# A change to a kernel

A Trainium2 kernel in raw Bass. Each change is traced through the code before it is run; then its result is given, and at the end why.

## The inputs

From the reference program:

~~~python
kernel_name = 'mk_early_fusion_embed_d1_tok_img768_r4_2223f8'
~~~

The reference program's inputs, by name, type and shape:

~~~text
x: float32 [32, 3, 84, 84]
x_txt: int32 [32, 128]
L0_tok_conv_w: float32 [192, 3, 16, 16]
L0_tok_conv_b: float32 [192]
L0_tok_pos_table: float32 [1024, 192]
L0_txt_turns: float32 [50257, 8]
L0_txt_poly_coeffs: float32 [8, 5, 192]
L0_txt_pos_table: float32 [512, 192]
L0_txt_ln_gamma: float32 [192]
L0_txt_ln_beta: float32 [192]
L0_attn_qkv_w: float32 [576, 192]
L0_attn_qkv_b: float32 [576]
L0_attn_proj_w: float32 [192, 192]
L0_attn_proj_b: float32 [192]
L0_ffn_Wg: float32 [3, 192]
L0_ffn_W1: float32 [3, 192, 768]
L0_ffn_b1: float32 [3, 768]
L0_ffn_W2: float32 [3, 768, 192]
L0_ffn_b2: float32 [3, 192]
~~~

## The kernel

This version passes the check below. Parts that the changes do not touch are left out, as marked.

~~~python
from contextlib import ExitStack
import numpy as np
import concourse.bass as bass
from concourse import mybir
ALU = mybir.AluOpType
ACT = mybir.ActivationFunctionType
F32 = mybir.dt.float32
BF16 = mybir.dt.bfloat16
I16 = mybir.dt.int16
I32 = mybir.dt.int32
AX = mybir.AxisListType.X
RMAX = bass.bass_isa.ReduceOp.max
P = 128
B, NI, NT = 32, 25, 128
N = NI + NT
T = B * N
IW = N - 32
ID = 32 - NI
C = 192
CK = (128, 64)
G = B // 4
NTILE = B + G
H, HD = 12, 16
HT = H // 4
RT = H + HT
E, FF = 3, 768
KI = 6
FT = FF // P
BIG = 3.0e38
# ... lines 30 to 32 left out
V_UNIT = 2.0 ** 40
P_UNIT = 2.0 ** 111 / V_UNIT
PARTS = 3
# ... lines 36 to 38 left out
def ds(start, size):
    return bass.ds(start, size)
class Ctx:
# ... lines 42 to 44 left out
    def sb(self, name, shape, dt=F32, stack=None):
        return (stack or self.stack).enter_context(self.nc.sbuf_tensor(name, shape, dt))
    def ps(self, name, shape, dt=F32, stack=None):
        return (stack or self.stack).enter_context(self.nc.psum_tensor(name, shape, dt))
    def sem(self, name):
        return self.stack.enter_context(self.nc.semaphore(name))
def embed(k, m):
    nc, d = k.nc, k.d
    Hres, xnT, ident = m["H"], m["xnT"], m["ident"]
# ... lines 54 to 56 left out
        sb = lambda n, s, t=F32: k.sb(n, s, t, st)
# ... lines 58 to 60 left out
        ids, feat, raw = sb("ids", [P, B], I32), sb("feat", [P, B, 64]), sb("raw", [P, B, 8])
# ... lines 62 to 84 left out
            def _(sp):
                sp.dma_start(ids[:, :], d["ids"]).then_inc(in_ids, 16)
                sp.dma_start(ident[:, :], d["ident"]).then_inc(in_ident, 16)
                for t, n in ((coef, "coef"), (postxt, "postxt"), (gamma, "gamma"), (beta, "beta")):
                    sp.dma_start(t[:, :], d[n]).then_inc(in_emb, 16)
                sp.dma_start(wimg[:, :, :], d["wimg"]).then_inc(in_wimg, 16)
                for i in range(PIECES):
                    cols = slice(i * G * P // PIECES, (i + 1) * G * P // PIECES)
                    sp.dma_start(patches[:, :, cols], d["patches"][:, :, cols]).then_inc(in_patch[i], 16)
                    if i == 0:
                        for t, n in ((posimg, "posimg"), (convb, "convb")):
                            sp.dma_start(t[:, :], d[n]).then_inc(in_conv, 16)
# ... lines 97 to 183 left out
                def collect(g):
                    act.wait_ge(xt_ps, g + 1)
                    for kt in range(2):
                        cols = xnT[0:CK[kt], kt, g * 4 * N:(g + 1) * 4 * N].rearrange("p (v n) -> p v n", n=N)
                        act.activation(cols[:, :, 0:NT], ptext[0:CK[kt], kt, :].rearrange("p (v n) -> p v n", n=P), ACT.Copy)
                        ins = act.activation(cols[:, :, NT:N], pimage[0:CK[kt], kt * P:(kt + 1) * P].rearrange("p (v n) -> p v n", n=32)[:, :, ID:32], ACT.Copy)
                    ins.then_inc(xt_out, 1)
# ... lines 191 to 267 left out
def chained(k, eng):
    def link(ins):
        k.steps_done += 1
        ins.then_inc(k.step_done, 1)
        eng.wait_ge(k.step_done, k.steps_done)
    return link
# ... lines 274 to 282 left out
    xnT, ident, xqT, wqT = m["xnT"], m["ident"], m["xqT"], m["wqT"]
    with ExitStack() as st:
        sb = lambda n, s, t=F32: k.sb(n, s, t, st)
# ... lines 286 to 289 left out
        qx, inv = m["qx"], sb("inv", [P, 2])
        ones, diag, csrow = sb("ones", [P, P]), sb("diag", [P, 2, P]), sb("csrow", [P, C])
        wp16, wpb = sb("wp16", [P, 9, C], I16), sb("wpb", [P, 9, 2 * P], BF16)
        xi = sb("xi", [P, 2, T], I16)
        identb = m["identb"]
        pcs, pw = k.ps("pcs", [P, 512], F32, st), k.ps("pw", [P, 2, 1024], BF16, st)
        in_w, chmm, lns, cs_raw, csd, csps, xr, xred, wready, wps, wcp = (
            k.sem(x) for x in ("in_w", "chmm", "lns", "cs_raw", "csd", "csps", "xr", "xred", "wready", "wps", "wcp"))
        with nc.Block() as block:
            @block.sync
            def _(sp):
                for t, n in ((wc, "wc"), (wp, "wp"), (wd, "wd")):
                    sp.dma_start(t[:, :, :], d[n]).then_inc(in_w, 16)
                sp.dma_start(m["biasp"][:, :], d["biasp"]).then_inc(in_w, 16)
                sp.dma_start(m["biasd"][:, :], d["biasd"]).then_inc(in_w, 16)
                sp.wait_ge(in_w, 80)
            @block.gpsimd
            def _(pool):
                pool.wait_ge(xr, 1)
                pool.partition_all_reduce(mm2[:, :], mm1[:, :], P, RMAX).then_inc(xred, 1)
            @block.scalar
            def _(act):
                act.wait_ge(chmm, 1)
                act.activation(lng[:, :], cs[:, :], ACT.Ln).then_inc(lns, 1)
                act.activation(lnw[:, :], wmax[:, :], ACT.Ln).then_inc(lns, 1)
                act.wait_ge(cs_raw, 1)
                act.activation(cs[:, :], lng[:, :], ACT.Exp).then_inc(lns, 1)
            @block.tensor
            def _(pe):
                pe.wait_ge(csd, 1)
                for kt in range(2):
                    mm = pe.matmul(pcs[:, kt * P:kt * P + CK[kt]], ones[:, :], diag[:, kt, 0:CK[kt]], start=True, stop=True)
                mm.then_inc(csps, 1)
                pe.wait_ge(wready, 1)
                for kt in range(2):
                    pe.wait_ge(wready, 1)
                    for t in range(8):
                        mm = pe.transpose(pw[:, kt, t * P:(t + 1) * P], wpb[:, t, kt * P:kt * P + P], identb[:, :])
                    mm.then_inc(wps, 1)
                pe.wait_ge(wcp, 2)
                for kt in range(2):
                    mm = pe.transpose(pw[:, kt, 0:P], wpb[:, 8, kt * P:kt * P + P], identb[:, :])
                mm.then_inc(wps, 1)
# ... lines 333 to 399 left out
def range_h(k, m):
    nc = k.nc
    xqT, wqT = m["xqT"], m["wqT"]
    NCH, W = 24, T // 24
    with ExitStack() as st:
        sb = lambda n, s, t=F32: k.sb(n, s, t, st)
        top, low = sb("top", [P, 5, NCH]), sb("low", [P, 5, NCH])
        hm, mm1, mm2 = sb("hm", [P, 2, 5]), sb("hm1", [P, 2]), sb("hm2", [P, 2])
        ph = k.ps("ph", [P, 2, 6, 256], F32, st)
        prod, seen, hr, hred = (k.sem(x) for x in ("h_prod", "h_seen", "hr", "hred"))
        with nc.Block() as block:
            @block.tensor
            def _(pe):
                with pe.Fori(0, NCH // 2) as i:
                    for u in range(2):
                        pe.wait_ge(seen, i * 4 + 2 * u + 2)
                        for t in range(5):
                            for kt in range(2):
                                mm = pe.matmul(ph[:, u, t, 0:W], m["wdT"][:, kt, t * P:(t + 1) * P],
                                               xqT[:, kt, ds(i * (2 * W) + u * W, W)], start=(kt == 0), stop=(kt == 1))
                        mm.then_inc(prod, 1)
            @block.gpsimd
            def _(pool):
                pool.wait_ge(hr, 1)
                pool.partition_all_reduce(mm2[:, :], mm1[:, :], P, RMAX).then_inc(hred, 1)
# ... lines 425 to 444 left out
def quant_qkv(k, m):
    nc, d = k.nc, k.d
    xqT, xqI, wqT, qk, vt, vi = (m[x] for x in ("xqT", "xqI", "wqT", "qk", "vt", "vi"))
    NCH, W = B // 2, 2 * N
    with ExitStack() as st:
        sb = lambda n, s, t=F32: k.sb(n, s, t, st)
        qi = sb("qi", [P, 2, 3, W], I16)
        ones, diag, rows, ident = sb("ones_v", [P, P]), sb("diag_v", [P, 2, 3, P]), sb("rows_v", [P, 2, C]), m["ident"]
        vf, v16, unit = sb("vf", [P, 2, 2, C]), sb("v16", [P, 2, 2, C], I16), sb("v_unit", [P, 1])
        pq, pv = k.ps("pq", [P, 2, 3, 512], F32, st), k.ps("pv", [P, 2, 512], F32, st)
        q_prod, q_int, q_done, diag_ok, row_ps, v_prod, v_scaled, v_int, v_done, vrows, unit_set = (
            k.sem(x) for x in ("q_prod", "q_int", "q_done", "diag_ok", "row_ps", "v_prod", "v_scaled", "v_int", "v_done", "vrows", "unit_set"))
# ... lines 457 to 462 left out
        with nc.Block() as block:
# ... lines 464 to 495 left out
            def _(act):
                with act.Fori(0, NCH) as i:
                    for u in range(2):
                        act.wait_ge(q_prod, i * 2 + u + 1)
                        act.wait_ge(q_done, i * 2 + u + 1)
                        for t in range(3):
                            j = 3 * u + t
                            ins = act.activation(qi[:, u, t, :], pq[:, u, t, 0:W], ACT.Identity, scale=m["ap"][:, j:j + 1], bias=m["biasp"][:, j:j + 1])
                        ins.then_inc(q_int, 1)
            @block.vector
            def _(v):
# ... lines 507 to 512 left out
                for j, col in enumerate((m["ap"], m["biasp"])):
                    for t in range(3):
                        ins = v.tensor_scalar(diag[:, j, t, :], ident[:, :], col[:, 6 + t:7 + t], None, ALU.mult)
# ... lines 516 to 524 left out
                both = lambda j: rows[:, j, :].unsqueeze(1).to_broadcast([P, 2, C])
                def q_limit(i, u):
                    v.wait_ge(q_int, i * 2 + u + 3)
                    v.tensor_scalar(qk[:, ds(i * 2, 2), 3 * u:3 * u + 3, :].rearrange("p b t n -> p t b n"),
                                    qi[:, u, :, :].rearrange("p t (b n) -> p t b n", n=N), cap, None, ALU.min).then_inc(q_done, 1)
                def v_scale(z, n):
                    v.wait_ge(v_prod, n + 1)
                    v.tensor_tensor(vf[:, z, :, :], pv[:, z, 0:2 * C].rearrange("p (w c) -> p w c", c=C), both(0), ALU.mult).then_inc(v_scaled, 1)
# ... lines 533 to 554 stand in the diff
        self.kb, self.qb = m["kb"], m["qb"]
        self.loaded = [k.sem(f"{name}_loaded{i}") for i in range(2)]
        self.placed, self.scored = k.sem(name + "_placed"), k.sem(name + "_scored")
# ... lines 558 to 567 left out
    def place(self, pool, n, u):
        self.free(pool, n, u)
        for j in range(4):
            r = slice(32 * j, 32 * j + 32)
            ins = pool.tensor_copy(self.qb[r, u, :, j, :], self.m["qk"][r, n, 0:HT, IW:N])
# ... lines 573 to 577 left out
    def scores_at(self, pe, n, u, i, bank, top=None, pick=None):
# ... lines 579 to 587 left out
def range_scores(k, m):
    NB = RT // 3
    with ExitStack() as st:
        sb = lambda n, s, t=F32: k.sb(n, s, t, st)
        s = Stage(k, m, "rs", True)
        low, copy, spent = sb("score_low", [P, B]), sb("score_copy", [P, 2, RT, N]), sb("score_spent", [P, 2, RT * N], BF16)
        rmax, con, ident, pick = m["rmax"], m["con"], m["ident"], m["pick"]
# ... lines 595 to 598 left out
        vbd, own_ok = m["vbd"], k.sem("pick_own_ok")
# ... lines 600 to 607 left out
        with k.nc.Block() as block:
            @block.gpsimd
            def _(pool):
                pool.memset(m["qb"][:, :, :, :, :], 0.0).then_inc(cleared, 1)
                pool.memset(m["kb"][:, 1, :, :, :], 0.0).then_inc(cleared, 1)
                pool.wait_ge(cleared, 3)
                pairs(pool, lambda n, u: s.place(pool, n, u))
                pool.wait_ge(sr, 1)
                pool.partition_all_reduce(mm2[:, :], mm1[:, :], P, RMAX).then_inc(sred, 1)
            @block.sync
            def _(sp):
                sp.wait_ge(cleared, 3)
                s.load(sp, 0, 0)
                s.load(sp, 1, 1)
                with sp.Fori(1, B // 2) as i:
                    for u in range(2):
                        s.load(sp, i * 2 + u, u)
                for u in range(2):
                    sp.wait_ge(s.scored, (B - 1 + u) * NB)
                    m["at_stage"].load(sp, u, u)
            @block.scalar
            def _(act):
                def body(n, u):
                    for b in range(NB):
# ... lines 632 to 635 left out
                        act.activation(copy[:, u, 3 * b:3 * b + 3, :].rearrange("p w n -> p (w n)"), banks[:, b, 0:3 * N], ACT.Copy).then_inc(kept, 1)
                pairs(act, body)
                act.wait_ge(vbd_zero, 1)
# ... lines 639 to 645 stand in the diff
            @block.tensor
            def _(pe):
                def body(n, half, u):
                    s.ready(pe, n, half, u)
                    for b in range(NB):
                        if not early(n, 1):
                            pe.wait_ge(kept, (n - 1) * NB + b + 1)
                        s.scores_at(pe, n, u, b, banks[:, b, :])
                for u in range(2):
                    body(u, 0, u)
                with pe.Fori(1, B // 2) as i:
                    for u in range(2):
                        body(i * 2 + u, i, u)
            @block.vector
            def _(v):
# ... lines 661 to 712 left out
def attention(k, m):
# ... lines 714 to 718 left out
    with ExitStack() as st:
        sb = lambda n, s, t=F32: k.sb(n, s, t, st)
        s = m["at_stage"]
        vt, vbd, con, identb = (m[x] for x in ("vt", "vbd", "con", "identb"))
        pick, tops, line = m["pick"], m["tops"], m["line"]
        c = lambda i: con[:, i:i + 1]
        below, pw = sb("below", [P, RT, N], BF16), sb("pow2", [P, RT, N], I16)
        dist = oct_ = sb("octave", [P, RT, N], I16)
        ex, top = sb("expo", [P, RT, N]), sb("weight_top", [P, RT, N])
        tot, inv = sb("total", [P, RT]), sb("inv_total", [P, RT])
        step, index = sb("octave_step", [P, P], BF16), sb("p_index", [P, 3])
        topT, row_top = sb("top_rows", [P, B // 2, P], BF16), sb("row_top", [P, 2, P], BF16)
        old = m["vi"].rearrange("p g c -> p (g c)")
# ... lines 732 to 737 stand in the diff
        pT, po = k.ps("at_pT", [P, 2, 1024], BF16, st), k.ps("at_out", [P, 512], F32, st)
        sem = lambda *names: (k.sem("at_" + y) for y in names)
        set_up, top_first, topT_ps, topT_sb, passed = sem("set_up", "top_first", "topT_ps", "topT_sb", "passed")
        evicted, clipped, oct_done, pw_done, rem_done, sq_done = sem("evicted", "clipped", "oct_done", "pw_done", "rem_done", "sq_done")
# ... lines 742 to 747 stand in the diff
        bank = lambda a, b: a[:, 3 * b:3 * b + 3, :].rearrange("p w n -> p (w n)")
        def steps(eng, body):
# ... lines 750 to 760 left out
        def first(n, count):
            return isinstance(n, int) and n < count
# ... lines 763 to 766 left out
        def rows_of(chunk):
            low = 64 * (chunk // 2)
            return topT[low:low + PARTS * RT, chunk % 2 * CHUNK:(chunk % 2 + 1) * CHUNK, :].rearrange("p n q -> p (n q)")
        with k.nc.Block() as block:
            @block.sync
            def _(sp):
                def values(n, u):
# ... lines 774 to 784 stand in the diff
                for u in range(2):
                    row(4 + u, u, 0)
                sp.wait_ge(topT_sb, B // CHUNK)
                with sp.Fori(3, B // 4) as i:
# ... lines 789 to 796 left out
            def _(pe):
# ... lines 798 to 824 left out
                def turn(n, u, which):
                    for g in which:
                        pe.wait_ge(pt_done, n * 2 + min(g, 1) + 1)
                        pe.wait_ge(pi_done, n * 2 + min(g, 1) + 1)
                        slot = (u + g) % 2
                        if first(n, 1) and g < 2:
                            pe.wait_ge(topT_sb, 3 + slot)
                        else:
                            pe.wait_ge(ev_done, n * GROUPS + g - 1)
                        for j in range(6):
                            t = 6 * g + j
                            src = pt[:, t, :] if t < RT else pi[:, 4 * (t - RT):4 * (t - RT) + 4, :].rearrange("p j n -> p (j n)")
                            mm = pe.transpose(pT[:, slot, j * P:(j + 1) * P], src, identb[:, :])
                        mm.then_inc(tr_done, 1)
# ... lines 839 to 855 stand in the diff
                    if now is not None:
                        n, u, half = now
                        scores(n, u, half, range(3, NB))
                    for chunk in chunks_at(i, kk):
# ... lines 860 to 866 left out
                    if nxt is not None:
                        scores(*nxt, (1, 2))
                    if now is not None:
                        remainder(n, u, range(NB))
# ... lines 871 to 877 stand in the diff
            def _(act):
                def keep_tops(chunk):
                    act.wait_ge(topT_ps, chunk + 1)
                    if chunk == 0:
                        act.activation(row_top[0:PARTS * RT, :, :].rearrange("p u q -> p (u q)"), pT[0:PARTS * RT, 0, 0:2 * P], ACT.Copy).then_inc(top_first, 1)
                    act.activation(rows_of(chunk), pT[0:PARTS * RT, chunk % 2, :], ACT.Copy).then_inc(topT_sb, 1)
# ... lines 884 to 900 left out
                def powers(n, u):
                    if not first(n, 1):
                        act.wait_ge(pv_done, n)
                    for g in range(GROUPS):
                        slot = pT[:, (u + g) % 2, :]
# ... lines 906 to 908 left out
                        else:
                            power(ptT[:, :, NT:N], slot[:, 0:3 * P].rearrange("p (h n) -> p h n", n=32)[:, :, ID:32])
                            power(piT[:, :, :], slot[:, 3 * P:6 * P].rearrange("p (t n) -> p t n", n=P)).then_inc(ev_done, 1)
                def lines(n):
                    for h, half in enumerate(halves):
                        act.wait_ge(w_done, n * 2 + h + 1)
                        act.activation(flat(line, half), flat(ex, half), ACT.Identity, scale=0.5, bias=index[:, 2:3]).then_inc(y_done, 1)
                def squares(n, u):
                    if not first(n, 1):
                        act.wait_ge(a_done, n)
                        act.wait_ge(y_done, n * 2)
# ... lines 920 to 934 stand in the diff
                        indices(last[0])
                        powers(last[0], last[1])
                    if mid is not None:
# ... lines 938 to 947 stand in the diff
                v.memset(index[:, 1:2], -128.0 * (INDEX + DEEPEST - 16)).then_inc(set_up, 1)
# ... lines 949 to 954 stand in the diff
                        nf = yf[0]
                    if yb is not None:
                        nb = yb[0]
                        v.wait_ge(pw_done, nb + 1)
                        for t in range(RT):
                            if t % 3 == 0:
                                v.wait_ge(sq_done, nb * NB + t // 3 + 1)
                            ins = v.scalar_tensor_tensor(ex[:, t, :], ex[:, t, :], c(7), pw[:, t, :].bitcast(BF16),
# ... lines 963 to 999 left out
                    if yj is not None:
                        v.wait_ge(pk_done, nj + 1)
                        v.tensor_scalar(pkT[:, :, :].bitcast(I16), pkT[:, :, :].bitcast(I16), float(INDEX + DEEPEST - 16), float(INDEX + DEEPEST - 16),
                                        ALU.max, ALU.subtract).then_inc(pl_done, 1)
                        v.wait_ge(pl_done, nj + 1)
                        v.tensor_scalar(pjT[:, :, :].bitcast(I16), pkT[:, :, :].bitcast(I16), 128.0, None, ALU.mult).then_inc(pj_done, 1)
                    if yb is not None:
                        wait_apart(v, a_done, nb + 1, passed)
                        for h, half in enumerate(halves):
# ... lines 1009 to 1039 stand in the diff
                    pool.wait_ge(red, i + 1)
# ... lines 1041 to 1048 stand in the diff
                for q in range(2):
# ... lines 1050 to 1132 stand in the diff
    with v.Fori(0, groups) as g:
        wait_apart(v, kept, g + 1, passed)
        for w in range(4):
# ... lines 1136 to 1140 left out
        v.tensor_copy(mv[:, ds(g * 4, 4), :], mv4[:, :, :]).then_inc(kept, 1)
    v.wait_ge(kept, groups + 1)
def ffn_inputs(k, m):
    d, Hres, ident = k.d, m["H"], m["ident"]
    xh, xl, w1h, w1l, w2h, w2l, sel, gw, gwi = (m[x] for x in ("xh", "xl", "w1h", "w1l", "w2h", "w2l", "sel", "gw", "gwi"))
    with ExitStack() as st:
        sb = lambda n, s, t=F32: k.sb(n, s, t, st)
# ... lines 1148 to 1151 left out
        sums, sumx, gp, ones = sb("f_sums", [P, 2, 2, B]), sb("f_sum", [P, 2, B]), sb("f_gp", [P, 2, E, B]), sb("f_ones", [P, P])
        lg, mx, tot, hit, one = sb("f_lg", [P, E, B]), sb("f_mx", [P, B]), sb("f_tot", [P, B]), sb("f_hit", [P, 2, B]), sb("f_one", [P, B])
        ptx, pim, pg = k.ps("f_ptx", [P, 2, 512], F32, st), k.ps("f_pim", [P, 2, 512], F32, st), k.ps("f_pg", [P, 512], F32, st)
        loaded, var, rooted, xn_done, xt_ps, xt_hi, xt_out, zeroed, gready, gps, eready, edone = (
            k.sem("f_" + x) for x in ("loaded", "var", "rooted", "xn_done", "xt_ps", "xt_hi", "xt_out", "zeroed", "gready", "gps", "eready", "edone"))
# ... lines 1157 to 1164 left out
            def _(sp):
                sp.dma_start(w1[:, :, :, :], d["w1"]).then_inc(loaded, 16)
                sp.dma_start(w2[:, :, :, :], d["w2"]).then_inc(loaded, 16)
                sp.dma_start(wg[:, :, :], d["wg"]).then_inc(loaded, 16)
                sp.dma_start(m["b2"][:, :, :], d["b2"]).then_inc(loaded, 16)
                sp.dma_start(m["b2c"][:, :, :], d["b2c"]).then_inc(loaded, 16)
            @block.gpsimd
            def _(pool):
                pool.memset(xh[64:P, 1, :], 0.0).then_inc(zeroed, 1)
                pool.memset(xl[64:P, 1, :], 0.0).then_inc(zeroed, 1)
                pool.wait_ge(zeroed, 2)
                pool.memset(xh[64:65, 1, :], 1.0).then_inc(zeroed, 1)
# ... lines 1177 to 1268 left out
    out, Hres = k.d["out"], m["H"]
    xh, xl, w1h, w1l, w2h, w2l, sel, gw, gwi, b2 = (m[x] for x in ("xh", "xl", "w1h", "w1l", "w2h", "w2l", "sel", "gw", "gwi", "b2"))
    with ExitStack() as st:
        sb = lambda n, s, t=F32: k.sb(n, s, t, st)
# ... lines 1273 to 1276 left out
        h_acc, h_act, g_hi, g_split, y_acc, y_bias, y_out, i_bias, i_out, image_out = (
            k.sem("e_" + x) for x in ("h_acc", "h_act", "g_hi", "g_split", "y_acc", "y_bias", "y_out", "i_bias", "i_out", "image_out"))
# ... lines 1279 to 1343 left out
            def _(act):
                act.sem_inc(h_act, 4)
                with act.Fori(0, B // 2) as i:
                    for u in range(2):
                        n = i * 2 + u
                        act.wait_ge(g_room, n + 1)
                        for b in range(2):
                            act.wait_ge(h_acc, n * 2 + b + 1)
                            act.activation(g[:, u, 3 * b:3 * b + 3, :].rearrange("p f n -> p (f n)"), p1[:, u, b, 0:3 * N], ACT.Gelu).then_inc(h_act, 1)
# ... lines 1353 to 1392 left out
def build(nc, d):
    with ExitStack() as stack:
        k = Ctx(nc, stack, d)
        m = {}
        m["H"] = k.sb("Hres", [P, NTILE, C])
        m["ident"] = k.sb("ident", [P, P])
        m["identb"] = k.sb("identb", [P, P], BF16)
# ... lines 1400 to 1403 left out
        m["qkflat"] = k.sb("qk", [P, 6 * T], BF16, att)[:, :]
        m["qk"] = m["qkflat"].rearrange("p (b t n) -> p b t n", b=B, n=N)
        att2 = ExitStack()
        m["rmax"] = k.sb("rmax", [P, B, RT], F32, att2)
        m["vt"], m["vi"] = k.sb("vt", [P, B, 3 * P], BF16, att2), k.sb("vi", [P, G, 3 * P], BF16, att2)
        mid = ExitStack()
        with mid:
# ... lines 1411 to 1413 left out
            m["xnT"] = m["qkflat"][:, 0:4 * T].bitcast(F32).rearrange("p (t n) -> p t n", t=2)
            embed(k, m)
            quant_inputs(k, m)
# ... lines 1417 to 1431 stand in the diff
        m["sel"], m["gw"], m["gwi"], m["b2"], m["b2c"] = k.sb("sel", [P, B], I32), k.sb("gw", [P, B]), k.sb("gwi", [P, G]), k.sb("b2", [P, E, C]), k.sb("b2c", [P, 2, E])
        ffn_inputs(k, m)
        experts(k, m)
def layout(i):
# ... lines 1436 to 1458 left out
    r["wc"] = wc.reshape(2, P, 3 * C).transpose(1, 0, 2)
    wp, bp = np.zeros((3 * H, 32, C), np.float32), np.zeros((3 * H, 32), np.float32)
    wp[:, :HD], bp[:, :HD] = qw.reshape(3 * H, HD, C), qb.reshape(3 * H, HD)
# ... lines 1462 to 1472 stand in the diff
    r["w2"] = f["L0_ffn_W2"].reshape(E, FT, P, C).transpose(2, 0, 1, 3)
    wg = np.zeros((2 * P, E), np.float32)
    wg[:C] = f["L0_ffn_Wg"].T
    r["wg"] = wg.reshape(2, P, E).transpose(1, 0, 2)
    b2 = np.zeros((2 * P, E), np.float32)
# ... lines 1478 to 1492 left out
~~~

## The check

Each version is built for the chip and then run in the instruction-level simulator with its race detector on. The run must end, and the outputs must be finite and agree with the reference within bounds. A version can fail by a data race, a semaphore race, a deadlock, NaN or inf, wrong values, a read of memory that it has not written, or a refusal by the build. The simulator fills memory that was never written with NaN and refuses most reads of bytes that still belong to an earlier tile. The race detector takes semaphore waits and drains, with what follows from them, as order. Queue order serves between TensorE's matmuls and transposes, except in the row-tile case below; on another engine it does not order a compute instruction's write after an earlier compute instruction's read, whatever the distance. It also counts as data races, when nothing orders them, two engines on one PSUM bank and 32-partition quadrant, reads included; two matmuls from different row tiles of one tiling mode into one bank and quadrant; and two Pool instructions in which different Q7 cores both read or both write the same 16 partitions, the cores being counted from each operand's start partition. A wait on an engine's compute instruction covers its earlier compute instructions. Most reads of SBUF or PSUM bytes last written under another tensor's name are refused, padding included.

## Change 1, to the kernel above

~~~diff
--- before.py
+++ after.py
@@ -533,22 +533,22 @@
                 def v_shift(z, n):
                     v.wait_ge(v_scaled, n + 3)
                     v.tensor_tensor(v16[:, z, :, :], vf[:, z, :, :], both(1), ALU.add).then_inc(v_int, 1)
-                def v_limit(z, n, out, scale):
+                def v_limit(z, n, out, scale, pairs):
                     v.wait_ge(v_int, n + 1)
-                    v.tensor_scalar(out.rearrange("p w (h f) -> p (w h) f", f=32)[:, :, 0:HD],
-                                    v16[:, z, :, :].rearrange("p w (h f) -> p (w h) f", f=HD), cap, scale, ALU.min, ALU.mult).then_inc(v_done, 1)
+                    whole = v16[:, z, :, :].rearrange("p w (r q f) -> p (w r) q f", q=2, f=HD) if pairs else v16[:, z, :, :].rearrange("p w (h f) -> p (w h) f", f=HD)
+                    v.tensor_scalar(out, whole, cap, scale, ALU.min, ALU.mult).then_inc(v_done, 1)
                 def body(i, z):
                     q_limit(i, 0)
                     v_scale(z, i)
                     q_limit(i, 1)
                     v_shift(z, i)
-                    v_limit(z, i, vt[:, ds(i * 2, 2), :], V_UNIT)
+                    v_limit(z, i, vt[:, ds(i * 2, 2), :].rearrange("p w (r x f) -> p (w r) x f", x=4, f=HD)[:, :, 0:4:3, :], V_UNIT, True)
                 chunks(v, body)
                 v.wait_ge(unit_set, 4)
                 for g in range(G // 2):
                     v_scale(g % 2, NCH + g)
                     v_shift(g % 2, NCH + g)
-                    v_limit(g % 2, NCH + g, vi[:, 2 * g:2 * g + 2, :], unit[:, 0:1])
+                    v_limit(g % 2, NCH + g, vi[:, 2 * g:2 * g + 2, :].rearrange("p w (h f) -> p (w h) f", f=32)[:, :, 0:HD], unit[:, 0:1], False)
 class Stage:
     def __init__(self, k, m, name, placing):
         self.m, self.placing = m, placing
@@ -639,7 +639,7 @@
                 for c in range(4):
                     for j in range(4):
                         dst = vbd.rearrange("p (g c) t j f -> p g c t j f", c=4)[32 * j:32 * j + 32, :, c, :, j, :]
-                        src = m["vi"].rearrange("p g (t j f) -> p g t j f", j=4, f=32)[32 * c:32 * c + 32, :, :, j, :]
+                        src = m["vi"].rearrange("p g (t j f) -> p g t j f", j=4, f=32)[32 * c:32 * c + 32, :, :, j, 0:HD]
                         act.activation(dst, src, ACT.Copy)
                 act.wait_ge(own_ok, 2)
                 act.activation(pick[:, :, :], own[:, :].unsqueeze(2).to_broadcast([P, RT, N]), ACT.Copy)
@@ -732,6 +732,7 @@
         pt = old[:, 0:RT * P].rearrange("p (t n) -> p t n", n=P)
         vs = old[:, RT * P:RT * P + 6 * P].rearrange("p (u c) -> p u c", u=2)
         piT = old[:, RT * P + 6 * P:RT * P + 9 * P].rearrange("p (t n) -> p t n", n=P)
+        vbs, zero = sb("v_image_row", [P, 2, HT * 4 * HD], BF16), sb("zero_column", [P, 2], BF16)
         pi, ptT = sb("p_image", [P, RT, 32], BF16), sb("pT_text", [P, H, N], BF16)
         pjT, pkT = sb("pT_both", [P, HT, 32], BF16), sb("pT_index", [P, HT, 32], BF16)
         banks, rem = k.ps("at_banks", [P, 3, 512], F32, st), k.ps("at_rem", [P, 2, 512], F32, st)
@@ -742,6 +743,7 @@
         e_done, tot_done, inv_done, w_done, a_done, y_done, i_done = sem("e_done", "tot_done", "inv_done", "w_done", "a_done", "y_done", "i_done")
         pi_done, pt_done, pk_done, pl_done, pj_done, tr_done, ev_done, pv_done, out_done = sem(
             "pi_done", "pt_done", "pk_done", "pl_done", "pj_done", "tr_done", "ev_done", "pv_done", "out_done")
+        pj_loaded = k.sem("pj_loaded")
         vs_in, top_in = ([k.sem(f"at_{x}{u}") for u in range(2)] for x in ("vs_in", "top_in"))
         halves = (slice(0, HALF), slice(HALF, RT))
         flat = lambda a, r: a[:, r, :].rearrange("p w n -> p (w n)")
@@ -774,11 +776,14 @@
                     if not first(n, 2):
                         sp.wait_ge(pv_done, n - 1)
                     sp.dma_start(vs[:, u, :], vt[:, n, :]).then_inc(vs_in[u], 16)
+                    sp.dma_start(vbs[:, u, :], vbd[:, n, :, :, :].rearrange("p t j f -> p (t j f)")).then_inc(vs_in[u], 16)
                 def row(n, u, upper):
                     s.load(sp, n, u)
                     low = 64 * upper
                     sp.dma_start(row_top[0:PARTS * RT, u, :], topT[low:low + PARTS * RT, n - upper * (B // 2), :]).then_inc(top_in[u], 16)
                     values(n - 2, u)
+                for t, x in ((m["pj_raw"], "wproj"), (m["pj_brow"], "projb")):
+                    sp.dma_start(t[:, :, :] if x == "wproj" else t[:, :], k.d[x]).then_inc(pj_loaded, 16)
                 sp.wait_ge(topT_sb, 1)
                 for u in range(2):
                     row(2 + u, u, 0)
@@ -839,17 +844,21 @@
                 def weighted(n, u, half):
                     pe.wait_ge(ev_done, n * GROUPS + GROUPS)
                     pe.wait_ge(pj_done, n + 1)
-                    pe.wait_ge(vs_in[u], half * 16 + 16)
-                    if not first(n, 1):
-                        pe.wait_ge(out_done, n)
+                    pe.wait_ge(vs_in[u], half * 32 + 32)
+                    if u == 0:
+                        if not first(n, 1):
+                            pe.wait_ge(out_done, half)
+                        pe.matmul(po[:, 0:1], identb[:, :], zero[:, 0:1], start=True, stop=False, skip_group_check=True)
+                    block = lambda b: (32 * ((6 * u + b) % 4), (6 * u + b) // 4 * N)
                     for t in range(HT):
-                        lhs = vbd[:, n, t, :, :].rearrange("p j f -> p (j f)")
-                        pe.matmul(po[:, t * N:t * N + NT], lhs, piT[:, t, :], start=(t == 0), stop=False, skip_group_check=True)
-                        pe.matmul(po[:, t * N + NT:(t + 1) * N], lhs, pjT[:, t, ID:32], start=False, stop=False, skip_group_check=True)
-                        for j in range(4):
-                            h = 4 * t + j
-                            mm = pe.matmul(po[32 * j:32 * j + 32, t * N:(t + 1) * N], vs[:, u, h * 32:h * 32 + 32], ptT[:, h, :],
-                                           start=False, stop=(h == H - 1), skip_group_check=True)
+                        lhs = vbs[:, u, t * 4 * HD:(t + 1) * 4 * HD]
+                        p, q = block(2 * t)
+                        pe.matmul(po[p:p + 64, q:q + NT], lhs, piT[:, t, :], start=False, stop=False, skip_group_check=True)
+                        pe.matmul(po[p:p + 64, q + NT:q + N], lhs, pjT[:, t, ID:32], start=False, stop=False, skip_group_check=True)
+                    for h in (0, 2, 4, 6, 1, 3, 5, 7, 8, 10, 9, 11):
+                        p, q = block(h // 2)
+                        mm = pe.matmul(po[p:p + 32, q:q + N], vs[:, u, h * 32:h * 32 + 32], ptT[:, h, :],
+                                       start=False, stop=(h == H - 1), skip_group_check=True)
                     mm.then_inc(pv_done, 1)
                 def body(i, kk):
                     now, last, nxt = batch(i, kk, 0), batch(i, kk, 2), batch(i, kk, -1)
@@ -871,7 +880,7 @@
                     if last is not None:
                         weighted(*last)
                 turn_tops(0)
-                pe.wait_ge(set_up, 5)
+                pe.wait_ge(set_up, 6)
                 scores(0, 0, 0, range(0, 3))
                 steps(pe, body)
             @block.scalar
@@ -920,15 +929,15 @@
                     for b in range(NB):
                         act.wait_ge(rem_done, n * NB + b + 1)
                         act.activation(bank(ex, b), rem[:, (u + b) % 2, 0:3 * N], ACT.Square, bias=c(5)).then_inc(sq_done, 1)
-                def collect(n):
+                def collect(n, pair):
                     act.wait_ge(pv_done, n + 1)
-                    act.activation(out_f32(m)[:, n, :], po[:, 0:HT * N], ACT.Copy, scale=P_UNIT).then_inc(out_done, 1)
+                    act.activation(out_f32(m)[:, pair, :], po[:, 0:HT * N], ACT.Copy, scale=P_UNIT).then_inc(out_done, 1)
                 def body(i, kk):
                     now, mid, last, gone = (batch(i, kk, lag) for lag in range(4))
                     if now is not None:
                         distances(now[0])
-                    if gone is not None:
-                        collect(gone[0])
+                    if gone is not None and gone[1] == 1:
+                        collect(gone[0], gone[2])
                     for chunk in chunks_at(i, kk):
                         keep_tops(chunk)
                     if last is not None:
@@ -938,10 +947,10 @@
                         lines(mid[0])
                     if now is not None:
                         squares(now[0], now[1])
-                act.wait_ge(set_up, 5)
+                act.wait_ge(set_up, 6)
                 keep_tops(0)
                 steps(act, body)
-                collect(B - 1)
+                collect(B - 1, B // 2 - 1)
             @block.vector
             def _(v):
                 v.memset(index[:, 0:1], INDEX + DEEPEST - 253.0 - 0.5 + 1.0 / 256.0).then_inc(set_up, 1)
@@ -949,6 +958,7 @@
                 v.memset(index[:, 2:3], 0.5).then_inc(set_up, 1)
                 v.tensor_scalar(step[:, :], identb[:, :], c(1), -2.0 ** 118, ALU.mult, ALU.mult).then_inc(set_up, 1)
                 v.memset(row_top[:, :, :], 0.0).then_inc(set_up, 1)
+                v.memset(zero[:, :], 0.0).then_inc(set_up, 1)
                 def body(i, kk):
                     yf, yb, yj = batch(i, kk, 0), batch(i, kk, 1), batch(i, kk, 2)
                     if yf is not None:
@@ -1009,31 +1019,48 @@
                             wait_apart(v, y_done, nb * 2 + h + 1, passed)
                             v.tensor_tensor(flat(top, half).bitcast(I32), flat(top, half).bitcast(I32), flat(line, half).bitcast(I32), ALU.add).then_inc(i_done, 1)
                 steps(v, body)
+                link = chained(k, v)
+                raw, w16, wb, ws, wi, diag = (m["pj_" + x] for x in ("raw", "w16", "wb", "ws", "wi", "diag"))
+                link(v.memset(m["pj_ones"][:, :], 1.0))
+                v.wait_ge(pj_loaded, 32)
+                link(v.tensor_reduce(ws[:, :], raw[:, :, :], AX, ALU.max, apply_absolute_value=True))
+                link(v.tensor_scalar(ws[:, :], ws[:, :], 1e-8, 1.0 / 127.0, ALU.max, ALU.mult))
+                link(v.reciprocal(wi[:, :], ws[:, :]))
+                for q in range(2):
+                    link(v.tensor_scalar(diag[:, q, :], m["ident"][:, :], ws[:, q:q + 1], None, ALU.mult))
+                    link(v.tensor_scalar(w16[:, q, :], raw[:, q, :], wi[:, q:q + 1], None, ALU.mult))
+                link(v.tensor_scalar(wb[:, :, :], w16[:, :, :], -128.0, 127.0, ALU.max, ALU.min))
+                seen = B // 2 - 2
+                m["pj_seen"] = seen
+                v.wait_ge(out_done, seen)
+                link(v.tensor_reduce(m["pj_top"][:, :], m["qkflat"].bitcast(F32)[:, 0:seen * HT * N], AX, ALU.max))
 def out_f32(m):
-    return m["qkflat"].bitcast(F32).rearrange("p (b n) -> p b n", b=B)
+    return m["qkflat"].bitcast(F32)[:, 0:B // 2 * HT * N].rearrange("p (b n) -> p b n", n=HT * N)
 def project(k, m):
-    Hres, ident, identb, qh, qo, qp = (m[x] for x in ("H", "ident", "identb", "qh", "qo", "qp"))
-    CH = B // 2
+    Hres, ident, identb, qh, qo, qp, wb, diag, brow, ones, top_out = (
+        m[x] for x in ("H", "ident", "identb", "qh", "qo", "qp", "pj_wb", "pj_diag", "pj_brow", "pj_ones", "pj_top"))
+    PAIRS, CHUNKS, SLOTS = B // 2, 4, 4
+    UNITS = PAIRS + G // 2
+    WT = 4
     with ExitStack() as st:
         sb = lambda n, s, t=F32: k.sb(n, s, t, st)
-        wraw, w16, wb = sb("pj_w", [P, 2, HT * P]), sb("pj_w16", [P, 2, HT * P], I16), sb("pj_wb", [P, 2, HT * P], BF16)
-        wT = sb("pj_wT", [P, HT, 2 * P], BF16)
-        ws, wi, ones, diag = sb("pj_ws", [P, 2]), sb("pj_wi", [P, 2]), sb("pj_ones", [P, P]), sb("pj_diag", [P, 2, P])
-        row, brow, pad = sb("pj_row", [P, C]), sb("pj_brow", [P, C]), sb("pj_pad", [P, 2])
+        wT = sb("pj_wT", [P, WT, 2 * P], BF16)
+        bias, part, onesb = sb("pj_bias", [P, C]), sb("pj_part", [P, PARTS, C], BF16), sb("pj_onesb", [P, P], BF16)
+        brows = sb("pj_brows", [P, 2, C], BF16)
+        row = sb("pj_row", [P, C])
         mm = [sb(f"pj_mm{i}", [P, 2]) for i in range(4)]
-        inv = sb("pj_inv", [P, 1])
-        o16, oT, oI = sb("pj_o16", [P, 2, 2, HT * N], I16), sb("pj_oT", [P, HT, B, N], BF16), sb("pj_oI", [P, HT, G * P], BF16)
-        Y = sb("pj_Y", [P, NTILE, C])
-        pw, pr, py = k.ps("pj_pw", [P, 1024], BF16, st), k.ps("pj_pr", [P, 512], F32, st), k.ps("pj_py", [P, 4, 512], F32, st)
-        loaded, wready, wps, wdone, rps, red, redd, oq, y_acc, y_mul, y_out = (
-            k.sem("pj_" + x) for x in ("loaded", "wready", "wps", "wdone", "rps", "red", "redd", "oq", "y_acc", "y_mul", "y_out"))
+        inv, tops = sb("pj_inv", [P, 1]), sb("pj_tops", [P, UNITS])
+        size = PAIRS * HT * N
+        spare = lambda i: m["qkflat"][:, (2 + i) * size:(3 + i) * size]
+        tiles = lambda a: a.rearrange("p (b t n) -> p b t n", b=PAIRS, t=HT)
+        oT, o16 = tiles(spare(0)), tiles(spare(1).bitcast(I16))
+        Y, y16 = sb("pj_Y", [P, NTILE, C]), m["vt"].rearrange("p b c -> p (b c)")[:, 0:NTILE * C].bitcast(I16)
+        pw, pr, py = k.ps("pj_pw", [P, 1024], BF16, st), k.ps("pj_pr", [P, 512], F32, st), k.ps("pj_py", [P, SLOTS, 512], F32, st)
+        wps, wdone, rps, red, redd, b_set, o_int, oq, y_acc, y_out = (
+            k.sem("pj_" + x) for x in ("wps", "wdone", "rps", "red", "redd", "b_set", "o_int", "oq", "y_acc", "y_out"))
         real = out_f32(m)
+        chunk = lambda a, c: a[:, c * PAIRS // CHUNKS:(c + 1) * PAIRS // CHUNKS, :, :].rearrange("p b t n -> p (b t n)")
         with k.nc.Block() as block:
-            @block.sync
-            def _(sp):
-                sp.dma_start(wraw[:, :, :], k.d["wproj"]).then_inc(loaded, 16)
-                sp.dma_start(brow[:, :], k.d["projb"]).then_inc(loaded, 16)
-                sp.dma_start(pad[:, :], k.d["pad"]).then_inc(loaded, 16)
             @block.gpsimd
             def _(pool):
                 for i in range(2):
@@ -1041,8 +1068,7 @@
                     pool.partition_all_reduce(mm[2 * i + 1][:, :], mm[2 * i][:, :], P, RMAX).then_inc(redd, 1)
             @block.tensor
             def _(pe):
-                pe.wait_ge(wready, 1)
-                for t in range(HT):
+                for t in range(WT):
                     for q in range(2):
                         x = pe.transpose(pw[:, (t * 2 + q) * P:(t * 2 + q + 1) * P], wb[:, q, t * P:(t + 1) * P], identb[:, :])
                 x.then_inc(wps, 1)
@@ -1050,83 +1076,83 @@
                     x = pe.matmul(pr[:, q * P:q * P + CK[q]], ones[:, :], diag[:, q, 0:CK[q]], start=True, stop=True)
                 x.then_inc(rps, 1)
                 pe.wait_ge(wdone, 1)
-                def product(slot, w, lhs):
-                    for t in range(HT):
-                        x = pe.matmul(py[:, slot, w * C:(w + 1) * C], lhs(t), wT[:, t, 0:C], start=(t == 0), stop=(t == HT - 1))
-                    return x
-                pe.wait_ge(oq, CH + 1)
-                with pe.Fori(0, B // 4) as i:
-                    for u in range(2):
-                        pe.wait_ge(y_mul, i * 2 + u + 1)
-                        for w in range(2):
-                            x = product(u, w, lambda t: oT[:, t, i * 4 + 2 * u + w, 0:NT])
-                        x.then_inc(y_acc, 1)
-                pe.wait_ge(oq, CH + 2)
-                for g in range(G // 2):
-                    pe.wait_ge(y_mul, B // 2 + g + 1)
+                pe.wait_ge(b_set, PARTS + 2)
+                def biased(unit):
+                    if unit >= SLOTS:
+                        pe.wait_ge(y_out, unit - SLOTS + 1)
+                    pe.matmul(py[:, unit % SLOTS, 0:2 * C], onesb[:, :], brows[:, :, :].rearrange("p w c -> p (w c)"), start=True, stop=False, skip_group_check=True)
+                def row_product(out, b, tokens, last):
+                    p, odd = b // 2, b % 2
+                    pe.matmul(out, oT[:, p, 2 * odd, tokens], wT[:, 3 * odd, 0:C], start=False, stop=False, skip_group_check=True)
+                    return pe.matmul(out, oT[:, p, 1, tokens], wT[:, 1 + odd, 0:C], start=False, stop=last, skip_group_check=True)
+                for unit in range(PAIRS):
+                    if unit % (PAIRS // CHUNKS) == 0:
+                        pe.wait_ge(oq, unit // (PAIRS // CHUNKS) + 1)
+                    biased(unit)
                     for w in range(2):
-                        x = product(g % 2, w, lambda t: oI[:, t, (2 * g + w) * P:(2 * g + w + 1) * P])
+                        x = row_product(py[:, unit % SLOTS, w * C:(w + 1) * C], 2 * unit + w, slice(0, NT), w == 1)
                     x.then_inc(y_acc, 1)
+                for unit in range(PAIRS, UNITS):
+                    biased(unit)
+                    for w in range(2):
+                        for j in range(4):
+                            b = 8 * (unit - PAIRS) + 4 * w + j
+                            x = row_product(py[32 * j:32 * j + 32, unit % SLOTS, w * C:(w + 1) * C], b, slice(IW, N), w == 1)
+                    x.then_inc(y_acc, 1)
+            @block.scalar
+            def _(act):
+                act.wait_ge(wps, 1)
+                act.activation(wT[:, :, :].rearrange("p t n -> p (t n)"), pw[:, :], ACT.Copy).then_inc(wdone, 1)
+                for c in range(CHUNKS):
+                    act.wait_ge(o_int, c + 1)
+                    act.activation(chunk(oT, c), chunk(o16, c), ACT.Copy).then_inc(oq, 1)
             @block.vector
             def _(v):
                 link = chained(k, v)
-                link(v.memset(ones[:, :], 1.0))
-                v.wait_ge(loaded, 48)
-                link(v.tensor_reduce(ws[:, :], wraw[:, :, :], AX, ALU.max, apply_absolute_value=True))
-                link(v.tensor_scalar(ws[:, :], ws[:, :], 1e-8, 1.0 / 127.0, ALU.max, ALU.mult))
-                link(v.reciprocal(wi[:, :], ws[:, :]))
-                for q in range(2):
-                    link(v.tensor_scalar(diag[:, q, :], ident[:, :], ws[:, q:q + 1], None, ALU.mult))
-                    link(v.tensor_scalar(w16[:, q, :], wraw[:, q, :], wi[:, q:q + 1], None, ALU.mult))
-                v.tensor_scalar(wb[:, :, :], w16[:, :, :], -128.0, 127.0, ALU.max, ALU.min).then_inc(wready, 1)
-                flat = m["qkflat"].bitcast(F32)
-                link(v.tensor_reduce(mm[0][:, 0:1], flat, AX, ALU.max))
+                flat = m["qkflat"].bitcast(F32)[:, 0:PAIRS * HT * N]
+                seen = m["pj_seen"] * HT * N
+                link(v.tensor_reduce(mm[0][:, 0:1], flat[:, seen:], AX, ALU.max))
                 link(v.tensor_reduce(mm[0][:, 1:2], flat, AX, ALU.min, negate=True))
-                link(v.tensor_scalar(mm[0][:, :], mm[0][:, :], qh[:, 0:1], None, ALU.mult))
-                v.tensor_tensor(mm[0][:, :], mm[0][:, :], pad[:, :], ALU.min).then_inc(red, 1)
-                v.wait_ge(wps, 1)
-                v.tensor_copy(wT[:, :, :].rearrange("p t n -> p (t n)"), pw[:, 0:HT * 2 * P]).then_inc(wdone, 1)
+                link(v.tensor_tensor(mm[0][:, 0:1], mm[0][:, 0:1], top_out[:, :], ALU.max))
+                v.tensor_scalar(mm[0][:, :], mm[0][:, :], qh[:, 0:1], None, ALU.mult).then_inc(red, 1)
+                link(v.memset(brows[:, :, :], 0.0))
+                link(v.memset(onesb[:, :], 1.0))
+                v.wait_ge(rps, 1)
+                link(v.reciprocal(bias[:, :], pr[:, 0:C]))
+                link(v.tensor_tensor(bias[:, :], bias[:, :], brow[:, :], ALU.mult))
                 v.wait_ge(redd, 1)
                 quant_params(v, link, mm[1], qo)
                 link(v.tensor_tensor(inv[:, :], qo[:, 1:2], qh[:, 0:1], ALU.mult))
-                v.wait_ge(rps, 1)
+                def integers(c):
+                    n = PAIRS // CHUNKS * HT * N
+                    v.tensor_scalar(chunk(o16, c), flat[:, c * n:(c + 1) * n], inv[:, 0:1], qo[:, 3:4], ALU.mult, ALU.min).then_inc(o_int, 1)
+                integers(0)
+                link(v.tensor_scalar(bias[:, :], bias[:, :], qo[:, 1:2], None, ALU.mult))
+                for i in range(PARTS):
+                    link(v.tensor_copy(part[:, i, :], bias[:, :]))
+                    if i < PARTS - 1:
+                        link(v.tensor_tensor(bias[:, :], bias[:, :], part[:, i, :], ALU.subtract))
+                for i in range(PARTS):
+                    r = slice(32 * i, 32 * i + 1)
+                    v.tensor_copy(brows[r, :, :], part[r, i, :].unsqueeze(1).to_broadcast([1, 2, C])).then_inc(b_set, 1)
+                v.sem_inc(b_set, 2)
+                for c in range(1, CHUNKS):
+                    integers(c)
                 link(v.tensor_scalar(row[:, :], pr[:, 0:C], qo[:, 0:1], None, ALU.mult))
-                o_int = k.sem("pj_o_int")
-                v.sem_inc(oq, 1)
-                with v.Fori(0, CH // 2) as i:
-                    for u in range(2):
-                        b2 = i * 4 + 2 * u
-                        n = i * 2 + u
-                        v.wait_ge(oq, n + 1)
-                        v.tensor_scalar(o16[:, u, :, :], real[:, ds(b2, 2), :], inv[:, 0:1], qo[:, 3:4], ALU.mult, ALU.min).then_inc(o_int, 1)
-                        v.wait_ge(o_int, n + 1)
-                        v.tensor_copy(oT[:, :, ds(b2, 2), :].rearrange("p t b n -> p b t n"), o16[:, u, :, :].rearrange("p b (t n) -> p b t n", t=HT)).then_inc(oq, 1)
-                v.wait_ge(oq, CH + 1)
-                for t in range(HT):
-                    ins = v.tensor_copy(oI[:, t, :].rearrange("p (b n) -> p b n", n=32), oT[:, t, :, IW:N])
-                ins.then_inc(oq, 1)
-                v.sem_inc(y_mul, 2)
-                both = lambda r: r[:, :].unsqueeze(1).to_broadcast([P, 2, C])
-                def collect(slot, n, out):
-                    v.wait_ge(y_acc, n + 1)
-                    v.tensor_tensor(out, py[:, slot, 0:2 * C].rearrange("p (w c) -> p w c", c=C), both(row), ALU.mult).then_inc(y_mul, 1)
-                    v.wait_ge(y_mul, n + 3)
-                    v.tensor_tensor(out, out, both(brow), ALU.add).then_inc(y_out, 1)
-                with v.Fori(0, B // 4) as i:
-                    for u in range(2):
-                        collect(u, i * 2 + u, Y[:, ds(i * 4 + 2 * u, 2), :])
-                for g in range(G // 2):
-                    collect(g % 2, B // 2 + g, Y[:, B + 2 * g:B + 2 * g + 2, :])
-                v.wait_ge(y_out, (B + G) // 2)
-                flat = lambda a: a[:, :, :].rearrange("p t c -> p (t c)")
-                link(v.tensor_reduce(mm[2][:, 0:1], flat(Y), AX, ALU.max))
-                link(v.tensor_reduce(mm[2][:, 1:2], flat(Y), AX, ALU.min, negate=True))
-                v.sem_inc(red, 1)
+                both = row[:, :].unsqueeze(1).to_broadcast([P, 2, C])
+                for unit in range(UNITS):
+                    out = Y[:, 2 * unit:2 * unit + 2, :]
+                    v.wait_ge(y_acc, unit + 1)
+                    v.tensor_tensor_reduce(out, py[:, unit % SLOTS, 0:2 * C].rearrange("p (w c) -> p w c", c=C), both, 1.0, -BIG,
+                                           ALU.mult, ALU.max, accum_out=tops[:, unit:unit + 1]).then_inc(y_out, 1)
+                v.wait_ge(y_out, UNITS)
+                allY = lambda a: a[:, :, :].rearrange("p t c -> p (t c)")
+                link(v.tensor_reduce(mm[2][:, 0:1], tops[:, :], AX, ALU.max))
+                v.tensor_reduce(mm[2][:, 1:2], allY(Y), AX, ALU.min, negate=True).then_inc(red, 1)
                 v.wait_ge(redd, 2)
                 quant_params(v, link, mm[3], qp)
-                y16 = oT[:, :, :, :].rearrange("p t b n -> p (t b n)")[:, 0:NTILE * C].bitcast(I16)
-                link(v.tensor_scalar(y16, flat(Y), qp[:, 1:2], qp[:, 3:4], ALU.mult, ALU.min))
-                link(v.scalar_tensor_tensor(flat(Hres), y16, qp[:, 0:1], flat(Hres), ALU.mult, ALU.add))
+                link(v.tensor_scalar(y16, allY(Y), qp[:, 1:2], qp[:, 3:4], ALU.mult, ALU.min))
+                link(v.scalar_tensor_tensor(allY(Hres), y16, qp[:, 0:1], allY(Hres), ALU.mult, ALU.add))
 def norm_stats(v, rows, stat, mv4, mv, groups, sem):
     stats, aggr, kept, passed = sem
     v.sem_inc(kept, 1)
@@ -1417,15 +1443,18 @@
             range_h(k, m)
             quant_qkv(k, m)
         with att:
-            m["vbd"] = k.sb("vbd", [P, B, HT, 4, 32], BF16, att2)
+            m["vbd"] = k.sb("vbd", [P, B, HT, 4, HD], BF16, att2)
             m["kb"], m["qb"] = k.sb("kb", [P, 2, HT, 4, N], BF16, att2), k.sb("qb", [P, 2, HT, 4, 32], BF16, att2)
             m["pick"], m["line"] = k.sb("pick", [P, RT, N], BF16, att2), k.sb("line", [P, RT, N], F32, att2)
             m["tops"] = m["line"][:, :, :].rearrange("p t n -> p (t n)").bitcast(BF16)[:, 0:B * PARTS * RT].rearrange("p (b i t) -> p b i t", i=PARTS, t=RT)
+            for x, s, t in (("raw", [P, 2, 4 * P], F32), ("w16", [P, 2, 4 * P], I16), ("wb", [P, 2, 4 * P], BF16), ("ws", [P, 2], F32), ("wi", [P, 2], F32),
+                            ("diag", [P, 2, P], F32), ("brow", [P, C], F32), ("ones", [P, P], F32), ("top", [P, 1], F32)):
+                m["pj_" + x] = k.sb("pj_" + x, s, t, att2)
             m["at_stage"] = Stage(k, m, "at", False)
             range_scores(k, m)
             attention(k, m)
+            project(k, m)
             att2.close()
-            project(k, m)
         m["xh"], m["xl"] = k.sb("xh", [P, 2, T], BF16), k.sb("xl", [P, 2, T], BF16)
         m["w1h"], m["w1l"] = k.sb("w1h", [P, 2, E, FF], BF16), k.sb("w1l", [P, 2, E, FF], BF16)
         m["w2h"], m["w2l"] = k.sb("w2h", [P, E, FT, C], BF16), k.sb("w2l", [P, E, FT, C], BF16)
@@ -1462,11 +1491,12 @@
     r["wp"], r["biasp"] = wp.reshape(9, P, C).transpose(1, 0, 2), bp.reshape(9, P).T
     dense = [slice(i, i + P) for i in (0, 128, 256, 384, 448)]
     r["wd"], r["biasd"] = np.stack([qw[i] for i in dense], 1), np.stack([qb[i] for i in dense], 1)
-    pwr = np.zeros((2 * P, H, 32), np.float32)
-    pwr[:C, :, :HD] = f["L0_attn_proj_w"].reshape(C, H, HD)
-    r["wproj"] = pwr.reshape(2, P, H * 32).transpose(1, 0, 2)
+    pj = f["L0_attn_proj_w"]
+    pwr = np.zeros((2 * P, 4 * P), np.float32)
+    for low, first, last in ((0, 0, P), (P, P, C), (2 * P + 64, 0, 64), (3 * P, 64, C)):
+        pwr[:C, low:low + last - first] = pj[:, first:last]
+    r["wproj"] = pwr.reshape(2, P, 4 * P).transpose(1, 0, 2)
     r["projb"] = rows(f["L0_attn_proj_b"])
-    r["pad"] = np.repeat(np.where(np.arange(P) % 32 < HD, BIG, -BIG).astype(np.float32)[:, None], 2, 1)
     w1 = np.zeros((2 * P, E, FF), np.float32)
     w1[:C], w1[C] = f["L0_ffn_W1"].transpose(1, 0, 2), f["L0_ffn_b1"]
     r["w1"] = w1.reshape(2, P, E, FF).transpose(1, 0, 2, 3)
~~~

### Trace

1. Hunks in order.
- `v_limit`: `vt` columns regrouped; `vi` unchanged.
- `vbd` fill: source narrowed to `0:HD`.
- attention: new `vbs`, `zero`, `pj_loaded`.
- sync: a second DMA on `vs_in[u]`, two weight DMAs.
- `weighted`: `po` packs two batches; `out_done` counts pairs.
- `set_up` goes from 5 to 6.
- `collect` runs per pair.
- vector tail: weight quantisation and `pj_top`.
- `project` rewritten, with `oT`, `o16`, `y16` placed on `qkflat` and `vt`.
- `build`: `vbd` halved, `pj_*` in `att2`, `project` before `att2.close()`.
- `layout`: `wproj` has four 128-column parts, `pad` removed.

2. `vt` layout. `(r x f)` with x=4, f=16 gives 384 = 6·64, and `0:4:3` picks x=0 and 3. Head 2r lands at 64r..64r+15, head 2r+1 at 64r+48..64r+63. Output and input are both [P,12,2,16]. In 32-wide slices, even heads hold values low and odd heads high, so both can add into one 32-row block. The other halves must be zero. The store that zeroes `vt` is in left-out lines; a whole clear serves, a clear of only the old pads would not. This stays open.

3. `vbd` is now [P,B,3,4,16]. Destination [32,8,3,16] matches the source `[..., j, 0:HD]`. The zeroing behind `vbd_zero` is left out, but `act.wait_ge(vbd_zero, 1)` stands before the copies.

4. Placement in `po`. `block(b)` for u=0: b=0..3 at rows 0,32,64,96, column 0; b=4,5 at rows 0,32, column 153. For u=1: b=0,1 at rows 64,96, column 153; b=2..5 at column 306. Image writes start at (0,0), (64,0), (0,153), then (64,153), (0,306), (64,306), all 64 rows. The last column is 459, inside one bank of 512. All twelve blocks are filled.

5. Do the accumulate bits come out right? The first instruction for u=0 is the `zero` matmul with `start=True` on 128 rows. The Trainium skill's PSUM page says such a matmul clears the bits of the whole bank on the quadrants it writes. Column 0 then holds 0 with its bit set. Each block's image matmuls cover q..q+128 and q+128..q+153, overwriting where clear; both head matmuls then add. For u=1 no start is issued, so the u=0 sums survive, and its blocks were clear. `stop` has no effect on data. All operands have K=128, so no second row tile appears.

6. Pair handshake. Batch 0: `first(n, 1)` skips the wait. Batch 2: `out_done` ≥ 1, given by `collect(1, 0)` after `pv_done` ≥ 2. Batch 30: `out_done` ≥ 15, from pair 14. ACT collects batch n−1 at its step n+2 before needing `weighted(n)`, the same lag as before. The final `collect(B - 1, B // 2 - 1)` writes pair 15. No cycle arises here. Other waiters on `out_done` in left-out lines cannot be seen.

7. Can 32 on `vs_in[u]` be met by the wrong DMA? The round has two increments of 16, and `half * 32 + 32` needs both. The next pair of DMAs into the slot stands behind `sp.wait_ge(pv_done, n - 1)`, after batch n−2 was consumed, which also frees `vbs`. `zero` is written by the sixth `set_up` increment, and PE waits for 6; ACT's 6 matches too.

8. `out_f32` pair p occupies fp32 459p..459p+458, the former qk of batch p, and is written after batch 2p+1 has been weighted. Those scores used loads already completed. The vector tail reads pairs 0..13 after `v.wait_ge(out_done, seen)` with seen=14, while ACT may write 14 and 15: disjoint bytes. `pj_loaded` 32 needs both DMAs. Each tail operation goes through `link`, so reads after writes on the Vector engine are waited for.

9. Space. New `att2` tensors: 4096+2048+2048+8+8+1024+768+512+4 = 10516 bytes; `vbs` and `zero` 772; `vbd` drops 12288. Attention shrinks by 1000. `project` under the same `att2` takes about 2048+768+1152+256+768+768+32+4+80+30720 = 36596, against attention's roughly 42900. So it fits where attention fits. Project PSUM is 1+1+4 banks.

10. Spare views: size 7344; `real` covers bf16 elements 0..14687, `oT` 14688..22031, `o16` 22032..29375, ending exactly at 6T = 29376. `y16` needs 7680 of `vt`'s 12288 elements, still live because `att2.close()` follows.

11. Weights. `wT` part 0 holds features 0..127; part 1 has 128..191 on rows 0..63; part 2 has 0..63 on rows 64..127; part 3 has 64..191. `row_product` uses tiles 0 and 1 with parts 0 and 1 for even b, tiles 2 and 1 with parts 3 and 2 for odd b. This matches step 4, and the zero halves mask the other batch. `pw` takes 8·128 = 1024 bf16, one bank.

12. Bias and waits. `b_set` 5 = three copies + `sem_inc` 2; the sequencer's 2 may arrive early, yet 5 still needs every copy. Parts sit on rows 0, 32, 64 of a cleared `brows`, summed by `onesb`. The value brow/ws·qo[1] times `row` restores brow. PE reuses a slot at unit 4 after `y_out` ≥ 1, at unit 19 after 16. `oq` is 1 at unit 0, 4 at unit 12; image units follow. The removed `wready` is replaced by the block change, since `wb` is finished with a link in attention. `pad` is not needed, as all 128 rows are real.

13. Image unit 16, w=1, j=3: b=7, pair 3, tokens 121..152, rows 96..127, tile B+1: correct. `tensor_tensor_reduce` has one PSUM input and an fp32 accumulator in `tops`; the final reduction waits `y_out` ≥ 20. The Trainium skill does not say how its arguments are ordered.

14. Weighing: no printed line fails. The riskiest new access is the `start=False` accumulation in `po`, closed by the `zero` matmul under `start=True`. The remaining doubt is the unseen clearing of `vt`, which would give unwritten data if it covered only the old pads. The forecast is a pass.

Verdict before the run: it passes the check (chance of passing: 73 in 100).

### Result

The version passed the check. It also gave the right result on a Trainium2 chip.

## Why change 1 passed

A near version failed with a data race:

~~~text
PsumBankConflict: PSUM bank conflict (core 0): PE WRITE(pj_py) and the earlier PE WRITE(pj_py) both use PSUM bank 2, partitions 0-31, and nothing orders them: the earlier instruction is PE instruction #3365 and engine PE is only synchronized with PE instructions through #3362. PSUM collision: two Tensor Engine matmuls from different row tiles (stationary operands at SBUF partitions 0 and 64, tiling mode 64x128) write the same PSUM bank quadrant (partitions 0-127 and 0-127) without ordering. The PE array runs different row tiles of one tiling mode concurrently; on trn2 this is NRT error 1004 (PSUM_COLLISION) at 4 or more fp32 columns per matmul and silently wrong sums at 1-2 columns.
[cut]
~~~

From that version to this one (the hunks that bear on the fault; 3 others are left out):

~~~diff
--- before.py
+++ after.py
@@ -1042,7 +1042,8 @@
     PAIRS, CHUNKS, SLOTS = B // 2, 4, 4
     UNITS = PAIRS + G // 2
+    WT = 4
     with ExitStack() as st:
         sb = lambda n, s, t=F32: k.sb(n, s, t, st)
-        wT = sb("pj_wT", [P, HT, 2 * P], BF16)
+        wT = sb("pj_wT", [P, WT, 2 * P], BF16)
         bias, part, onesb = sb("pj_bias", [P, C]), sb("pj_part", [P, PARTS, C], BF16), sb("pj_onesb", [P, P], BF16)
         brows = sb("pj_brows", [P, 2, C], BF16)
@@ -1083,8 +1084,6 @@
                 def row_product(out, b, tokens, last):
                     p, odd = b // 2, b % 2
-                    half = slice(64 * odd, 64 * odd + 64)
-                    full = 2 * odd
-                    pe.matmul(out, oT[:, p, full, tokens], wT[:, full, 0:C], start=False, stop=False, skip_group_check=True)
-                    return pe.matmul(out, oT[half, p, 1, tokens], wT[half, 1, 0:C], start=False, stop=last, skip_group_check=True)
+                    pe.matmul(out, oT[:, p, 2 * odd, tokens], wT[:, 3 * odd, 0:C], start=False, stop=False, skip_group_check=True)
+                    return pe.matmul(out, oT[:, p, 1, tokens], wT[:, 1 + odd, 0:C], start=False, stop=last, skip_group_check=True)
                 for unit in range(PAIRS):
                     if unit % (PAIRS // CHUNKS) == 0:
@@ -1493,8 +1492,9 @@
     dense = [slice(i, i + P) for i in (0, 128, 256, 384, 448)]
     r["wd"], r["biasd"] = np.stack([qw[i] for i in dense], 1), np.stack([qb[i] for i in dense], 1)
-    pwr = np.zeros((2 * P, HT * P), np.float32)
-    pwr[:C, 0:P], pwr[:C, 2 * P:] = f["L0_attn_proj_w"][:, 0:P], f["L0_attn_proj_w"][:, 64:C]
-    pwr[:C, P:P + 64], pwr[:C, P + 64:2 * P] = f["L0_attn_proj_w"][:, P:C], f["L0_attn_proj_w"][:, 0:64]
-    r["wproj"] = pwr.reshape(2, P, HT * P).transpose(1, 0, 2)
+    pj = f["L0_attn_proj_w"]
+    pwr = np.zeros((2 * P, 4 * P), np.float32)
+    for low, first, last in ((0, 0, P), (P, P, C), (2 * P + 64, 0, 64), (3 * P, 64, C)):
+        pwr[:C, low:low + last - first] = pj[:, first:last]
+    r["wproj"] = pwr.reshape(2, P, 4 * P).transpose(1, 0, 2)
     r["projb"] = rows(f["L0_attn_proj_b"])
     w1 = np.zeros((2 * P, E, FF), np.float32)
~~~

The near version broke in `row_product`. Two batches share PV tile 1: the even batch's last 64 features sit on rows 0-63, the odd batch's first 64 on rows 64-127. Each batch must use only its own half.

The near version sliced both operands, `oT[half, p, 1, tokens]` and `wT[half, 1, 0:C]`, so even batches contracted over partitions 0-63 and odd ones over 64-127. The message names those stationary starts, 0 and 64, in tiling mode 64x128, both writing `pj_py` in one bank. The pair is likely the two half matmuls of one text unit, whose two w halves lie in the same bank.

The rule comes from the message and the Trainium skill's PSUM and TensorE pages: different row tiles of one tiling mode run concurrently and may not write one bank and quadrant unordered. Queue order does not help there.

This version contracts over all 128 rows, `oT[:, p, 1, tokens]` with `wT[:, 1 + odd, 0:C]`, so only one row tile exists. Masking moves into the weights: `pwr` is zero except where filled, giving part 1 features 128-191 on rows 0-63 and part 2 features 0-63 on rows 64-127. `WT = 4` makes room for both. The other batch's rows meet zeros.

The trace in hindsight. The forecast was right. Step 11 came nearest to the fault: it recounted the four weight parts and saw that "the zero halves mask the other batch". It did not say that full-height operands also avoid row tiles in `py`; step 5 tested row tiles for `po` only, and step 14 named `po` as the riskiest access.

Step 4 is false in "The last column is 459": it is 306 + 152 = 458, and 459 is the count. Step 1's "two weight DMAs" are one weight and one bias, `wproj` and `projb`.

Steps 2 and 3 rested on left-out clears, step 13 on an unstated argument order. The pass and the correct chip result settle these doubts for this run.

To carry over. When matmuls into one PSUM bank are cut to partial partition ranges of the contraction, check whether their stationary operands start in different row tiles; full 128-row operands with zeroed weights keep them in one tile.
